# A change to a kernel

A Trainium2 kernel in raw Bass. Each change is traced through the code before it is run; then its result is given, and at the end why.

## The inputs

From the reference program:

~~~python
kernel_name = 'mk_adaln_attn_ffn_d1_seqx_r4_f1e08c'
~~~

The reference program's inputs, by name, type and shape:

~~~text
x: float32 [32, 64, 1024]
itok_B_0_15: int32 [32]
itok_B_0_7: int32 [32]
itok_B_2182_4065: int32 [32]
_lenS: int32 [32]
L0_cond_weights: float32 [16, 64, 64]
L0_attn_scales_q: float32 [8, 4096]
L0_attn_scales_k: float32 [8, 1024]
L0_attn_scales_v: float32 [8, 1024]
L0_attn_scales_o: float32 [32, 1024]
L0_attn_qw_q: int32 [1024, 4096]
L0_attn_qw_k: int32 [1024, 1024]
L0_attn_qw_v: int32 [1024, 1024]
L0_attn_qw_o: int32 [4096, 1024]
L0_cond2_W_sess: float32 [8, 64, 128]
L0_cond2_b_sess: float32 [8, 128]
L0_cond2_W2: float32 [128, 64]
L0_cond2_b2: float32 [64]
L0_ffn_W_base: float32 [1024, 1024]
L0_ffn_b_base: float32 [1024]
L0_ffn_W_router: float32 [8, 1024]
L0_ffn_A: float32 [8, 16, 1024]
L0_ffn_B: float32 [8, 1024, 16]
~~~

## The kernel

This version passes the check below. Parts that the changes do not touch are left out, as marked.

~~~python
import math
from contextlib import ExitStack
import concourse.bass as bass
from concourse import mybir
B, SEQ, H = 32, 64, 1024
TOK = B * SEQ
HD, NH, NKV = 128, 32, 8
REP = NH // NKV
HID, NEXP, RANK = 128, 8, 16
P = 128
KT = H // P
CH = 512
NC = TOK // CH
# ... lines 14 to 27 stand in the diff
P_UP = 2.0 ** 14
TINY = 2.0 ** -100
EXPONENT = 0x7F800000
# ... lines 31 to 37 stand in the diff
    ALU, ACT, X = mybir.AluOpType, mybir.ActivationFunctionType, mybir.AxisListType.X
    MAX = bass.bass_isa.ReduceOp.max
    ds = bass.ds
    ctx = ExitStack()
    with ctx:
        def sb(name, shape, dt):
            return ctx.enter_context(nc.sbuf_tensor(name, shape, dt))
        def pb(name, shape=(P, CH), dt=f32):
            return ctx.enter_context(nc.psum_tensor(name, list(shape), dt))
        def sem(name):
# ... lines 48 to 56 stand in the diff
        ra = work[:, 3072:4096].rearrange("p (s n) -> p s n", s=2)
# ... lines 58 to 72 left out
        small = sb("small", [P, 512], f32)
        misc = sb("misc", [P, 640], f32)
# ... lines 75 to 78 left out
        bits = sb("bits", [P, 16], i32)
        cidx = sb("cidx", [1, B], i32)
# ... lines 81 to 98 stand in the diff
                   wsess_in masks_made wsess_masked onehot_made bias_done bias_ready c2_in small_split small_hi
# ... lines 100 to 103 left out
        S = {n: sem(n) for n in names.split()}
# ... lines 105 to 138 left out
        id32 = small[:, 0:128]
        w2_t = small[:, 128:192]
        b2_t = small[:, 192:256]
        wr_t = small[:, 256:320].rearrange("p (k e) -> p k e", k=KT)
        tri_t = small[:, 320:384]
        row_t = small[:, 384:385]
        tt_t = small[:, 385:393]
        len_t = small[:, 393:409].bitcast(i32)
        seq_t = small[:, 409:441].bitcast(i32)
        ids_t = small[0:NEXP, 441:473].bitcast(i32)
        bias_t = small[:, 473:505]
        bs_t = misc[0:NEXP, 0:128]
# ... lines 151 to 161 left out
        UNIT_SCALE = {u: col(S4 + {"k": 1, "v": 2}.get(u, 0)) for u in UNITS}
# ... lines 163 to 178 left out
        def out_tile(t):
            return t % CT, t // CT
        def small_parts():
# ... lines 182 to 187 stand in the diff
            return cx[e][:, :].rearrange("p (m s) -> p m s", s=SEQ)
# ... lines 189 to 193 left out
        def load_cond(queue, i, odd, c):
            s = queue.value_load(cidx[0:1, ds(i * 2 + odd, 1)], min_val=0, max_val=15)
            queue.dma_start(wc[SEQ * odd:SEQ * (odd + 1), ds(i, 1), SEQ * odd:SEQ * (odd + 1)],
                            cond_w[ds(s, 1), :, :].rearrange("a c d -> c a d")).then_inc(wc_in[c], 16)
        @block.sync
        def _(sp):
# ... lines 200 to 204 left out
            sp.sem_inc(S["ctx_split"], 2)
            sp.sem_inc(S["o_done"], YT)
            sp.sem_inc(S["y_added"], YT)
# ... lines 208 to 222 left out
            def load_piece(g, z):
# ... lines 224 to 229 left out
                if z < QKV_PIECES:
# ... lines 231 to 233 left out
                    rows = 4 * P * half
                    src = qw[rows:rows + 4 * P, ds(col, HD)].rearrange("(k p) n -> p k n", p=P)
                    scale = s[4 * half:4 * half + 4, ds(col, HD)].partition_broadcast(P)
                    shape = "p (k n) -> p k n"
                    sp.dma_start(stage[:, slot, 0, :].bitcast(i32).rearrange(shape, k=4), src).then_inc(staged[slot], 16)
                    sp.dma_start(stage[:, slot, 1, :].rearrange(shape, k=4), scale).then_inc(staged[slot], 16)
                else:
                    half, h = (z - QKV_PIECES) // REP, (z - QKV_PIECES) % REP
                    src = q_o[ds(g * (REP * HD) + h * HD, HD), half * 512:half * 512 + 512]
# ... lines 243 to 248 stand in the diff
                with sp.Fori(CT * c, CT * (c + 1)) as i:
# ... lines 250 to 253 left out
                    load_x(c + 1)
# ... lines 255 to 272 stand in the diff
                if k >= 2:
                    sp.wait_ge(S["wb_read"], k - 1)
                sp.dma_start(work[:, H * (k % 2):H * (k % 2 + 1)], w_base_t[P * k:P * (k + 1), :]).then_inc(wb_in[k % 2], 16)
# ... lines 276 to 278 left out
            load_stats(w_router_t.rearrange("(k p) e -> p k e", p=P), 64, "stats2_in", work)
            load_stats(w2, 64, "stats2_in", work)
# ... lines 281 to 286 stand in the diff
                    sp.dma_start(ws[SEQ * odd:SEQ * (odd + 1), ds(i, 1), :],
                                 w_sess[ds(s, 1), :, :].rearrange("a c d -> c a d")).then_inc(S["wsess_in"], 16)
            sp.wait_ge(S["probs_split"], 2 + 2 * NKV * NC)
            for z in range(WB_PIECES + A_PIECES):
                if z >= 2:
                    sp.wait_ge(S["wf_split"], z - 1)
                dst = wstage[:, z % 2, :]
                if z < A_PIECES:
                    dst = dst.rearrange("p (k n) -> p k n", k=4)
                    src = a_t[CH * z:CH * (z + 1), :].rearrange("(k p) n -> p k n", p=P)
                else:
                    k, n0 = (z - A_PIECES) // 2, 512 * (z % 2)
                    src = w_base_t[P * k:P * (k + 1), n0:n0 + 512]
                sp.dma_start(dst, src).then_inc(wf_in[z % 2], 16)
                if z == 1:
                    sp.wait_ge(S["o_done"], YT + YT * NKV * NC)
                    sp.dma_start(bc_t, b_cat).then_inc(S["bcat_in"], 16)
            sp.wait_ge(S["xf_split"], 2 * NT)
            for n in range(2):
                sp.dma_start(bb[n], b_base[512 * n:512 * (n + 1)].partition_broadcast(P)).then_inc(S["bb_in"], 16)
            for t in range(NT):
# ... lines 308 to 315 stand in the diff
            def over_partitions(ready, count, lo, hi, done):
                gp.wait_ge(S[ready], count)
                gp.partition_all_reduce(top[:, lo:hi], stat[:, lo:hi], P, MAX).then_inc(S[done], 1)
# ... lines 319 to 324 stand in the diff
            over_partitions("stat_x1", 1, T_X1, T_X1 + 1, "top_x1")
            for i in range(NT):
                for kh in range(2):
                    gp.wait_ge(S["src_biased"], 2 * i + kh + 1)
# ... lines 329 to 332 left out
        def _(dve):
# ... lines 334 to 349 left out
            def dequant_split(g, z):
                scale = UNIT_SCALE[UNITS[z // 2]] if z < QKV_PIECES else col(S4 + 3)
# ... lines 352 to 354 left out
            def dequant(g, z):
                dequant_scale(g, z)
                dequant_scale(g, z + 1)
                dequant_split(g, z)
                dequant_split(g, z + 1)
# ... lines 360 to 367 left out
            at = 0
            for n, size in ((T_CW, 512), (T_S4, 256), (T_S4 + 1, 64), (T_S4 + 2, 64), (T_S4 + 3, 256)):
# ... lines 370 to 375 stand in the diff
            def chunk_scale(c):
# ... lines 377 to 382 left out
            dve.wait_ge(S["top_w"], 1)
# ... lines 384 to 389 stand in the diff
                for k in range(KT):
                    n = c * KT + k
# ... lines 392 to 395 left out
                    dve.scalar_tensor_tensor(out=hid[:, 1, k, t], in0=cond_bank(n)[:, :], scalar=col(SH + c),
                                             in1=hid[:, 0, k, t], op0=ALU.mult, op1=ALU.subtract).then_inc(S["cond_split"], 1)
# ... lines 398 to 440 left out
            def rope_write(idx, part):
                u = UNITS[idx]
                if u == "k":
                    return kb[:, part, :].rearrange("p (b s) -> p b s", b=CB)
# ... lines 445 to 457 stand in the diff
                half = HD // 2
                if not isinstance(g, int) or m >= 1:
# ... lines 460 to 467 stand in the diff
                m = 5 * NC * g + (5 * c + roped_index(j))
                a = ra[:, roped_index(j) % 2, :].rearrange("p (b s) -> p b s", b=CB)
                dve.wait_ge(S["rope_hi"], m + 1)
                dve.tensor_tensor(rope_write(j, 1), a, rope_write(j, 0), ALU.subtract).then_inc(S["qk_ready"], 1)
            def v_split(p4):
                g, c = p4
                dve.wait_ge(S["v_hi"], NC * g + (c + 1))
                dve.scalar_tensor_tensor(out=vb[:, 1, :, :].rearrange("p t d -> p (t d)"), in0=pj[V_AT % 2][:, :], scalar=QKV_DOWN,
                                         in1=vb[:, 0, :, :].rearrange("p t d -> p (t d)"), op0=ALU.mult,
                                         op1=ALU.subtract).then_inc(S["proj_read"], 1)
            def soft_shift(g, c, h):
                r = 2 * NC * g + (2 * c + h)
                dve.wait_ge(S["scores_done"], r + 1 + 2)
                dve.wait_ge(S["probs_split"], r + 1)
                dve.scalar_tensor_tensor(out=sm[:, h, :, :], in0=score_bank[h][:, :].rearrange("p (b s) -> p b s", b=CB),
                                         scalar=col(F_SCORE + c), in1=tables(mask_t, CB), op0=ALU.mult,
                                         op1=ALU.add).then_inc(S["masked"], 1)
                dve.wait_ge(S["masked"], r + 1)
                dve.reduce_max(rmax[:, h, :], sm[:, h, :, :], X).then_inc(S["rowmaxed"], 1)
                dve.wait_ge(S["rowmaxed"], r + 1)
                dve.tensor_tensor(sm[:, h, :, :], sm[:, h, :, :], rmax[:, h, :].unsqueeze(2).broadcast_to([P, CB, SEQ]),
                                  ALU.subtract).then_inc(S["shifted"], 1)
            def soft_norm(g, c, h):
                r = 2 * NC * g + (2 * c + h)
                dve.wait_ge(S["exps"], r + 1)
                dve.reduce_sum(rsum[:, h, :], sm[:, h, :, :], X).then_inc(S["summed"], 1)
                dve.wait_ge(S["summed"], r + 1)
                dve.reciprocal(rinv[:, h, :], rsum[:, h, :]).then_inc(S["inverted"], 1)
                dve.wait_ge(S["inverted"], r + 1)
                dve.scalar_tensor_tensor(out=sm[:, h, :, :], in0=sm[:, h, :, :], scalar=P_UP,
                                         in1=rinv[:, h, :].unsqueeze(2).broadcast_to([P, CB, SEQ]), op0=ALU.mult,
                                         op1=ALU.mult).then_inc(S["probs"], 1)
# ... lines 500 to 510 left out
            def ctx_lo(g, c, h):
                r = 2 * NC * g + (2 * c + h)
                for e in range(2):
                    dve.wait_ge(S["ctx_hi"], 4 * NC * g + (4 * c + 2 * h + e + 1))
                    last = dve.scalar_tensor_tensor(out=ctx_dst(h, e, 1), in0=ctx_src(e), scalar=1.0 / P_UP,
                                                    in1=ctx_dst(h, e, 0), op0=ALU.mult, op1=ALU.subtract)
                last.then_inc(S["ctx_split"], 1)
            def x1_max(c, t):
# ... lines 519 to 525 stand in the diff
                    i, half = out_tile(t)
                    dst = y[:, CT * c + i, 512 * half:512 * half + 512]
                    dve.scalar_tensor_tensor(out=dst, in0=banks[t % len(banks)][:, :], scalar=col(F_OUT + c), in1=dst,
# ... lines 529 to 556 stand in the diff
                ctx_lo(g, c, 0)
# ... lines 558 to 606 stand in the diff
                    elif t == 3:
# ... lines 608 to 610 left out
                    elif t == 6:
# ... lines 612 to 621 stand in the diff
                if j == V_AT:
                    v_split((0, 0))
# ... lines 624 to 631 stand in the diff
            group(NKV - 1, last=True).then_inc(S["x1_maxed"], 1)
# ... lines 633 to 720 left out
            for n in range(2 * NT):
                dst = y[:, n // 2, 512 * (n % 2):512 * (n % 2) + 512]
# ... lines 723 to 728 left out
        def _(act):
# ... lines 730 to 733 left out
            def dequant_hi(g, z):
                scale = UNIT_SCALE[UNITS[z // 2]] if z < QKV_PIECES else col(S4 + 3)
                act.wait_ge(S["dq_scaled"], PIECES * g + z + 1)
                act.activation(piece_dst(z), w32[:, z % 2, :], ACT.Copy, scale=scale).then_inc(S["dq_hi"], 1)
            act.wait_ge(S["idx_in"], 32)
            act.wait_ge(S["wc_zero"], 1)
# ... lines 740 to 745 stand in the diff
                    n = c * KT + k
                    act.wait_ge(S["cond_done"], n + 1)
                    act.activation(hid[:, 0, k, CH * c:CH * (c + 1)], cond_bank(n)[:, :], ACT.Copy,
                                   scale=col(SH + c)).then_inc(S["cond_hi"], 1)
                act.wait_ge(S["w_scales_ready"], 1)
# ... lines 751 to 756 stand in the diff
                a = ra[:, roped_index(j) % 2, :].rearrange("p (b s) -> p b s", b=CB)
                u = UNITS[j]
                dst = kb[:, 0, :].rearrange("p (b s) -> p b s", b=CB) if u == "k" else qb[:, u // 2, 0, :, u % 2, :]
                act.wait_ge(S["rope_sum"], m + 1)
                act.wait_ge(S["scores_done"], 2 * NC * g + 2 * c + 2)
                act.activation(dst, a, ACT.Copy).then_inc(S["rope_hi"], 1)
            def v_hi(p4):
                g, c = p4
                act.wait_ge(S["proj_done"], NU * NC * g + (NU * c + V_AT + 1))
                act.wait_ge(S["pv_done"], 2 * NC * g + 2 * c + 2)
                act.activation(vb[:, 0, :, :].rearrange("p t d -> p (t d)"), pj[V_AT % 2][:, :], ACT.Copy,
                               scale=QKV_DOWN).then_inc(S["v_hi"], 1)
            def exps(g, c, h):
                act.wait_ge(S["shifted"], 2 * NC * g + (2 * c + h + 1))
                act.activation(sm[:, h, :, :], sm[:, h, :, :], ACT.Exp).then_inc(S["exps"], 1)
            def prob_hi(g, c, h):
# ... lines 773 to 775 left out
                act.activation(pp[:, 0, :], sm[:, h, :, :].rearrange("p b s -> p (b s)"), ACT.Copy).then_inc(S["probs_hi"], 1)
            def ctx_hi(g, c, h):
                r = 2 * NC * g + (2 * c + h)
                act.wait_ge(S["pv_done"], r + 1 + 2)
# ... lines 780 to 857 stand in the diff
            act.wait_ge(S["bias_ready"], 1)
            act.wait_ge(S["h2_scale_ready"], 1)
            def wf_hi(z):
                act.wait_ge(wf_in[z % 2], 16 * (z // 2 + 1))
                act.activation(wf_dst(z, 0), wstage[:, z % 2, :], ACT.Copy, scale=wf_scale(z)).then_inc(S["wf_hi"], 1)
            def source_hi(i):
                for kh in range(2):
                    act.wait_ge(S["src_ready"], 2 * i + kh + 1)
                    act.activation(source_dst(i, kh, 0), src_tmp[i % 2][kh].rearrange("p (k t) -> p k t", k=4),
                                   ACT.Copy).then_inc(S["xf_hi"], 1)
# ... lines 868 to 898 left out
        def _(pe):
            mm = nc.tensor.matmul
# ... lines 901 to 912 left out
            def project(p4, j):
# ... lines 914 to 923 stand in the diff
                        for k in range(KT):
                            for lw, lh in PARTS:
                                last = mm(bank[:, P * i:P * (i + 1)], hid[:, lw, k, CH * c + P * i:CH * c + P * (i + 1)],
                                          w_qkv[:, j, lh, k, :], start=(k == 0 and (lw, lh) == (0, 0)),
                                          stop=(k == KT - 1 and (lw, lh) == (1, 0)))
                else:
                    for k in range(KT):
                        for lw, lh in PARTS:
# ... lines 932 to 940 stand in the diff
                                  kb[:, lk, SEQ * b:SEQ * (b + 1)], start=(lq, lk) == (0, 0), stop=(lq, lk) == (1, 0))
                last.then_inc(S["scores_done"], 1)
# ... lines 943 to 950 left out
            def weigh_values(g, c, h):
# ... lines 952 to 954 left out
                pe.wait_ge(S["ctx_split"], r + 2)
                for j in range(CT):
                    for lv, lp in PARTS:
                        for e in range(2):
                            rows = slice(SEQ * e, SEQ * (e + 1))
                            last = mm(ctx_columns(e, j), vb[rows, lv, j, :],
                                      pt[rows, lp, j, :].rearrange("k (h s) -> k h s", h=2),
                                      start=(lv, lp) == (0, 0), stop=(lv, lp) == (1, 0))
# ... lines 963 to 979 stand in the diff
                    n0 = 512 * half
                    for h in range(REP):
                        for lc, lw in PARTS:
                            last = mm(banks[t % len(banks)][:, :], cb[:, lc, h, P * i:P * (i + 1)], w_out[:, h, lw, n0:n0 + 512],
                                      start=(h == 0 and (lc, lw) == (0, 0)), stop=(h == REP - 1 and (lc, lw) == (1, 0)))
                    last.then_inc(S["o_done"], 1)
# ... lines 986 to 994 stand in the diff
                    project(ahead, 2)
                weigh_values(g, c, 0)
                transpose_probs(g, c, 1)
                if ahead:
# ... lines 999 to 1006 stand in the diff
            def group(g, last=False):
                for c in range(NC):
                    step(g, c, (g, c + 1) if c + 1 < NC else (None if last else (g + 1, 0)),
                         early=last and c == NC - 2, scored=last and c == NC - 1)
            pe.wait_ge(S["consts_in"], 64)
# ... lines 1012 to 1022 stand in the diff
                for e in range(2):
                    rows = slice(SEQ * e, SEQ * (e + 1))
                    if i == 0 and e == 1:
                        pe.wait_ge(S["y_added"], YT * NC * NKV + YT)
# ... lines 1027 to 1031 left out
            def sources(i):
                pe.wait_ge(S["h2_split"], 4 * (i + 1))
                for kh in range(2):
                    if i:
                        pe.wait_ge(S["src_biased"], 2 * (i - 1) + kh + 1)
                    for kk in range(4):
                        for e in range(2):
                            k = 4 * kh + kk
                            at = SEQ * (2 * kk + e)
# ... lines 1041 to 1103 left out
def kernel(x, itok_B_0_15, itok_B_0_7, itok_B_2182_4065, _lenS, L0_cond_weights, L0_attn_scales_q,
# ... lines 1105 to 1110 left out
    def lay(a):
        return np.ascontiguousarray(np.asarray(a))
# ... lines 1113 to 1120 left out
    arrays = {
        "x_d": lay(x).reshape(TOK, H),
        "cond_d": lay(itok_B_0_15).reshape(1, B),
        "ids_d": lay(np.broadcast_to(np.asarray(itok_B_0_7), (NEXP, B))),
# ... lines 1125 to 1131 stand in the diff
        "wb_d": lay(np.asarray(L0_ffn_W_base).T), "bb_d": lay(L0_ffn_b_base),
        "wr_d": lay(np.asarray(L0_ffn_W_router).T),
# ... lines 1134 to 1146 left out
~~~

## The check

Each version is built for the chip and then run in the instruction-level simulator with its race detector on. The run must end, and the outputs must be finite and agree with the reference within bounds. A version can fail by a data race, a semaphore race, a deadlock, NaN or inf, wrong values, a read of memory that it has not written, or a refusal by the build. The simulator fills memory that was never written with NaN and refuses most reads of bytes that still belong to an earlier tile. The race detector takes semaphore waits and drains, with what follows from them, as order. Queue order serves between TensorE's matmuls and transposes, except in the row-tile case below; on another engine it does not order a compute instruction's write after an earlier compute instruction's read, whatever the distance. It also counts as data races, when nothing orders them, two engines on one PSUM bank and 32-partition quadrant, reads included; two matmuls from different row tiles of one tiling mode into one bank and quadrant; and two Pool instructions in which different Q7 cores both read or both write the same 16 partitions, the cores being counted from each operand's start partition. A wait on an engine's compute instruction covers its earlier compute instructions. Most reads of SBUF or PSUM bytes last written under another tensor's name are refused, padding included.

## Change 1, to the kernel above

~~~diff
--- before.py
+++ after.py
@@ -14,14 +14,18 @@
 CB = CH // SEQ
 CT = CH // P
 NT = TOK // P
-UNITS = ("k", 0, 1, 2, "v", 3)
-NU = len(UNITS)
+UNITS = ("k", 0, 1, "v", 2, 3)
+NU, NI = 4, 2
 V_AT = UNITS.index("v")
+NKT = NI * KT
+NADD = NI * (KT - 1)
 ROPED = [u for u in UNITS if u != "v"]
 WO_PIECES = 2 * REP
 QKV_PIECES = 2 * NU
 PIECES = WO_PIECES + QKV_PIECES
+INT_PIECES = 2 * NI
 YT = 2 * CT
+TILES_FIRST = 4
 W_BITS = 11
 H_BITS = 14
 QKV_DOWN = 2.0 ** -26
@@ -31,7 +35,7 @@
 WB_STATS = KT
 WB_PIECES = 2 * KT
 A_PIECES = 2
-def build(nc, x, cond_rep, ids_rep, seq_rep, len_rep, cond_w, s_q, s_k, s_v, s_o, q_q, q_k, q_v, q_o,
+def build(nc, x, cond_rep, ids_rep, seq_rep, len_rep, cond_w, s_q, s_q_cols, s_k, s_v, s_o, q_q, q_k, q_v, q_o,
           w_sess, b_sess, w2, b2, w_base_t, b_base, w_router_t, a_t, b_cat,
           rope_cos, rope_sin, neg_mask, ident16, ident32, row_of, t_of, tri, out):
     f32, f16, i32 = mybir.dt.float32, mybir.dt.float16, mybir.dt.int32
@@ -48,9 +52,17 @@
             return ctx.enter_context(nc.semaphore(name))
         y = sb("y", [P, NT, H], f32)
         hid = sb("hid", [P, 2, KT, TOK], f16)
-        wts = sb("wts", [P, 2 * KT * P * NU + 2 * REP * H], f16)
-        w_qkv = wts[:, 0:2 * KT * P * NU].rearrange("p (u l k n) -> p u l k n", u=NU, l=2, k=KT)
-        w_out = wts[:, 2 * KT * P * NU:].rearrange("p (h l n) -> p h l n", h=REP, l=2)
+        QKV_END = 2 * KT * P * NU
+        INT_END = QKV_END + KT * P * NI
+        ACC_END = INT_END + 2 * CH * NI
+        wts = sb("wts", [P, ACC_END + 2 * REP * H], f16)
+        w_qkv = wts[:, 0:QKV_END].rearrange("p (u l k n) -> p u l k n", u=NU, l=2, k=KT)
+        w_int = wts[:, QKV_END:INT_END].rearrange("p (u k n) -> p u k n", u=NI, k=KT)
+        acc = wts[:, INT_END:ACC_END].bitcast(f32).rearrange("p (u n) -> p u n", u=NI)
+        w_out = wts[:, ACC_END:].rearrange("p (h l n) -> p h l n", h=REP, l=2)
+        int_stage = sb("int_stage", [P, CH], i32)
+        int_raw = sb("int_raw", [P, NI * KT], f32)
+        int_scale = sb("int_scale", [P, NI * KT], f32)
         work = sb("work", [P, 5632], f32)
         stage = work[:, 0:2048].rearrange("p (s w n) -> p s w n", s=2, w=2)
         w32 = work[:, 2048:3072].rearrange("p (s n) -> p s n", s=2)
@@ -81,18 +93,19 @@
         sidx = sb("sidx", [1, B], i32)
         raw = hid[:, :, :, :].bitcast(f32).rearrange("p l k t -> p (l k t)")
         wc = cb[:, :, :, :].bitcast(f32).rearrange("p a h c -> p (a h c)").rearrange("p (i d) -> p i d", i=NT)
+        tile_buf = [small[:, 0:CH], misc[:, 0:CH]]
         pj = [pb("pj0"), pb("pj1")]
         sa, sbk, ex = pb("sa"), pb("sbk"), pb("ex")
         tp = pb("tp", (P, 2, CT, P), f16)
         cx = [pb("cx0"), pb("cx1")]
         score_bank = [sbk, sa]
-        out_bank = [ex, sa, sbk, pj[0]]
-        early_bank = [ex, pj[0], pj[1], cx[0]]
+        out_bank = [ex, sa, sbk]
+        early_bank = [ex, cx[0], cx[1]]
         names = """consts_in idx_in stats_in stats2_in wc_zero
                    stat_w stat_x stat_c2 stat_wb stat_x1 top_w top_x top_c2 top_wb top_x1
                    scal w_scales_ready h_scale_ready scales_ready
                    cond_done cond_hi cond_split
-                   dq_scaled dq_hi w_ready
+                   dq_scaled dq_hi w_ready int_in int_ready int_raw_in int_scaled kt_done kt_read added acc_read
                    proj_done proj_read rope_sum rope_hi qk_ready v_hi
                    scores_done masked rowmaxed shifted exps summed inverted probs probs_hi probs_split
                    tp_done pt_copied pv_done ctx_hi ctx_split o_done y_added wb_read
@@ -182,6 +195,12 @@
             return ((lambda part: w2h[:, part, :], w2_t, col(SC2 + 2)),
                     (lambda part: wrh[:, part, :, :].rearrange("p k e -> p (k e)"), small[:, 256:320], col(SC2 + 1)))
         cond_banks = [pj[0], pj[1], ex, cx[0], cx[1], sa, sbk]
+        def tile_bank(n, first):
+            return (ex, cx[0])[n % 2] if first else pj[n % 2]
+        def tiles_at(t):
+            if t == 0:
+                return range(0, TILES_FIRST + 2)
+            return range(min(NKT, TILES_FIRST + 2 * t), min(NKT, TILES_FIRST + 2 * t + 2))
         def cond_bank(n):
             return cond_banks[n % len(cond_banks)]
         def ctx_src(e):
@@ -243,6 +262,17 @@
                     scale = s_o[ds(g * REP + h, 1), half * 512:half * 512 + 512].rearrange("a n -> (a n)").partition_broadcast(P)
                     sp.dma_start(stage[:, slot, 0, :].bitcast(i32), src).then_inc(staged[slot], 16)
                     sp.dma_start(stage[:, slot, 1, :], scale).then_inc(staged[slot], 16)
+            def load_int(g, p):
+                if not isinstance(g, int) or p:
+                    sp.wait_ge(S["int_ready"], INT_PIECES * g + p)
+                rows = 4 * P * (p % 2)
+                sp.dma_start(int_stage[:, :].rearrange("p (k n) -> p k n", k=4),
+                             q_q[rows:rows + 4 * P, ds(g * (REP * HD) + (REP - NI + p // 2) * HD, HD)]
+                             .rearrange("(k p) n -> p k n", p=P)).then_inc(S["int_in"], 16)
+            def load_int_scales(g):
+                if not isinstance(g, int):
+                    sp.wait_ge(S["int_scaled"], g)
+                sp.dma_start(int_raw[:, :], s_q_cols[:, ds(g * (NI * KT), NI * KT)]).then_inc(S["int_raw_in"], 16)
             sp.wait_ge(S["idx_in"], 32)
             sp.wait_ge(S["wc_zero"], 1)
             for c in range(NC):
@@ -255,18 +285,18 @@
                 if c == 0:
                     load_piece(0, 0)
                     load_piece(0, 1)
+                    load_int_scales(0)
+                load_int(0, c)
             for dst, src in ((cos_t, rope_cos), (sin_t, rope_sin), (mask_t, neg_mask), (id16, ident16)):
                 sp.dma_start(dst[:, :], src).then_inc(S["consts_in"], 16)
-            for z in range(2, 2 * NU):
-                load_piece(0, z)
-            for dst, src in ((b2_t, b2.partition_broadcast(P)), (w2_t, w2), (bs_t, b_sess), (ids_t, ids_rep),
-                             (len_t, len_rep), (seq_t, seq_rep), (row_t, row_of), (tt_t, t_of), (tri_t, tri),
-                             (id32, ident32), (wr_t, w_router_t.rearrange("(k p) e -> p k e", p=P))):
-                sp.dma_start(dst, src).then_inc(S["c2_in"], 16)
-            for z in range(2 * NU, PIECES):
+            for z in range(2, PIECES):
                 load_piece(0, z)
             with sp.Fori(1, NKV) as g:
                 for z in range(PIECES):
+                    if z == QKV_PIECES:
+                        load_int_scales(g)
+                        for p in range(INT_PIECES):
+                            load_int(g, p)
                     load_piece(g, z)
             sp.wait_ge(S["dq_scaled"], PIECES * NKV)
             for k in range(WB_STATS):
@@ -281,6 +311,10 @@
             load_stats(w_sess.rearrange("s (q c) d -> (s q) (c d)", q=16), 512, "stats2_in", work)
             load_stats(b_sess.rearrange("s (q d) -> (s q) d", q=16), 8, "stats2_in", work)
             sp.wait_ge(S["qk_ready"], len(ROPED) * NKV * NC)
+            for dst, src in ((b2_t, b2.partition_broadcast(P)), (w2_t, w2), (bs_t, b_sess), (ids_t, ids_rep),
+                             (len_t, len_rep), (seq_t, seq_rep), (row_t, row_of), (tt_t, t_of), (tri_t, tri),
+                             (id32, ident32), (wr_t, w_router_t.rearrange("(k p) e -> p k e", p=P))):
+                sp.dma_start(dst, src).then_inc(S["c2_in"], 16)
             with sp.Fori(0, NT) as i:
                 for odd in range(2):
                     s = sp.value_load(sidx[0:1, ds(i * 2 + odd, 1)], min_val=0, max_val=7)
@@ -308,8 +342,7 @@
                 sp.wait_ge(S["result"], 2 * (t + 1))
                 sp.dma_start(out[P * t:P * (t + 1), :], y[:, t, :]).then_inc(S["stored"], 16)
             sp.wait_ge(S["stored"], 16 * NT)
-        FIRST_PIECES = ((0,), (), (), (2, 4))
-        LATE_PIECES = (6, 8, 10)
+        FIRST_PIECES = ((0,), (), (), (2,))
         @block.gpsimd
         def _(gp):
             gp.memset(wc, 0.0).then_inc(S["wc_zero"], 1)
@@ -319,6 +352,16 @@
             over_partitions("stat_w", 1, T_CW, T_S4 + 4, "top_w")
             for c in range(NC):
                 over_partitions("stat_x", c + 1, T_X + c, T_X + c + 1, "top_x")
+            with gp.Fori(0, NC * NKV) as s:
+                for n in range(NKT):
+                    i, k = n // KT, n % KT
+                    if k == 0:
+                        continue
+                    a = (KT - 1) * i + k - 1
+                    gp.wait_ge(S["kt_read"], NKT * s + (n + 1))
+                    if k > 1:
+                        gp.wait_ge(S["added"], NADD * s + a)
+                    gp.tensor_tensor(acc[:, i, :], acc[:, i, :], tile_buf[a % 2], ALU.add).then_inc(S["added"], 1)
             over_partitions("stat_wb", 1, T_WB, T_WB + 1, "top_wb")
             over_partitions("stat_c2", 1, T_A, T_W2 + 1, "top_c2")
             over_partitions("stat_c2", 1, T_WS, T_BS + 1, "top_c2")
@@ -370,6 +413,11 @@
                 last = absmax(stat[:, n:n + 1], raw[:, at:at + size])
                 at += size
             last.then_inc(S["stat_w"], 1)
+            def scale_ints(g):
+                dve.wait_ge(S["int_raw_in"], 16 * g + 16)
+                if not isinstance(g, int):
+                    dve.wait_ge(S["kt_read"], NKT * NC * g)
+                dve.tensor_scalar(int_scale[:, :], int_raw[:, :], UNIT_SCALE[0], None, ALU.mult).then_inc(S["int_scaled"], 1)
             def chunk_max(c):
                 dve.wait_ge(x_in[c], 16)
                 absmax(stat[:, T_X + c:T_X + c + 1], y[:, CT * c:CT * (c + 1), :].rearrange("p i n -> p (i n)")).then_inc(S["stat_x"], 1)
@@ -384,6 +432,7 @@
             link(dve.tensor_copy(col(M, 4), top[:, T_S4:T_S4 + 4]))
             pow2(S4, IS4, col(M, 4), 4, 0, W_BITS).then_inc(S["w_scales_ready"], 1)
             dve.wait_ge(S["w_scales_ready"], 1)
+            scale_ints(0)
             chunk_max(0)
             chunk_scale(0)
             for c in range(NC):
@@ -445,13 +494,17 @@
                 return qb[:, u // 2, part, :, u % 2, :]
             def rope(p4, j):
                 g, c = p4
-                n = NU * NC * g + (NU * c + j)
                 m = 5 * NC * g + (5 * c + roped_index(j))
-                bank = pj[j % 2]
+                if j < NU:
+                    bank, ready, count = pj[j % 2], "proj_done", NU * NC * g + (NU * c + j + 1)
+                    read, read_count = "proj_read", count
+                else:
+                    bank, ready, count = acc[:, j - NU, :], "added", NADD * NC * g + (NADD * c + (KT - 1) * (j - NU + 1))
+                    read, read_count = "acc_read", NI * NC * g + (NI * c + j - NU + 1)
                 a = ra[:, roped_index(j) % 2, :].rearrange("p (b s) -> p b s", b=CB)
                 b = rb[:, :].rearrange("p (b s) -> p b s", b=CB)
                 src = bank[:, :].rearrange("p (b s) -> p b s", b=CB)
-                dve.wait_ge(S["proj_done"], n + 1)
+                dve.wait_ge(S[ready], count)
                 if not isinstance(g, int) or m >= 2:
                     dve.wait_ge(S["qk_ready"], m - (1 if roped_index(j) else 0))
                 dve.tensor_tensor(a, src, tables(cos_t, CB), ALU.mult)
@@ -460,8 +513,8 @@
                     dve.wait_ge(S["rope_sum"], m)
                 dve.tensor_tensor(b[0:half], src[half:HD], sin_t[half:HD, :].unsqueeze(1).broadcast_to([half, CB, SEQ]), ALU.mult)
                 dve.tensor_tensor(b[half:HD], src[0:half], sin_t[0:half, :].unsqueeze(1).broadcast_to([half, CB, SEQ]),
-                                  ALU.mult).then_inc(S["proj_read"], 1)
-                dve.wait_ge(S["proj_read"], n + 1)
+                                  ALU.mult).then_inc(S[read], 1)
+                dve.wait_ge(S[read], read_count)
                 dve.tensor_tensor(a, a, b, ALU.add).then_inc(S["rope_sum"], 1)
             def rope_split(p4, j):
                 g, c = p4
@@ -519,7 +572,7 @@
                 dve.wait_ge(S["y_added"], YT * NC * (NKV - 1) + (YT * c + t + 1 + YT))
                 i, half = out_tile(t)
                 return absmax(x1max[:, YT * c + t:YT * c + t + 1], y[:, CT * c + i, 512 * half:512 * half + 512])
-            def add_out(g, c, between, last=False):
+            def add_out(g, c, ahead, between, last=False):
                 banks = early_bank if last and c == NC - 2 else out_bank
                 for t in range(YT):
                     dve.wait_ge(S["o_done"], YT * NC * g + (YT * c + t + 1 + YT))
@@ -529,28 +582,33 @@
                                              op0=ALU.mult, op1=ALU.add).then_inc(S["y_added"], 1)
                     if last and t:
                         x1_max(c, t - 1)
+                    if ahead and t in ROPE_AFTER:
+                        j = NU + ROPE_AFTER.index(t)
+                        rope(ahead, j)
+                        rope_split(ahead, j)
                     between(t)
                 if last:
                     return x1_max(c, YT - 1)
             dve.wait_ge(S["consts_in"], 64)
+            ROPE_AFTER = (2, 6)
             def step(g, c, ahead, extra, between, last=False):
                 if ahead or not last:
                     soft_shift(g, c, 0)
-                    soft_shift(g, c, 1)
-                    soft_norm(g, c, 0)
-                    soft_norm(g, c, 1)
                 if ahead:
                     rope(ahead, 0)
+                if ahead or not last:
+                    soft_norm(g, c, 0)
                 prob_split(g, c, 0)
+                soft_shift(g, c, 1)
                 if ahead:
                     rope_split(ahead, 0)
                     extra(0)
-                    rope(ahead, 1)
+                soft_norm(g, c, 1)
                 pt_copy(g, c, 0)
-                if ahead:
-                    rope_split(ahead, 1)
                 prob_split(g, c, 1)
                 if ahead:
+                    rope(ahead, 1)
+                    rope_split(ahead, 1)
                     extra(1)
                     rope(ahead, 2)
                 pt_copy(g, c, 1)
@@ -558,49 +616,35 @@
                 if ahead:
                     rope_split(ahead, 2)
                     extra(2)
-                    rope(ahead, 3)
+                    v_split(ahead)
+                    extra(3)
                 ctx_lo(g, c, 1)
-                if ahead:
-                    rope_split(ahead, 3)
-                    extra(3)
-                    v_split(ahead)
-                    extra(4)
-                    rope(ahead, 5)
-                    rope_split(ahead, 5)
-                    extra(5)
                 if last and c == NC - 2:
                     soft_shift(g, c + 1, 0)
-                return add_out(g, c, between, last)
+                return add_out(g, c, ahead, between, last)
             def group(g, last=False):
                 def nothing(j):
                     pass
-                def wo(j):
-                    if j >= 3:
-                        dequant(g, QKV_PIECES + 2 * (j - 3))
                 def wo_between(t):
-                    if t == 0:
-                        dequant(g, PIECES - 2)
-                def nxt(j):
-                    if j >= 3:
-                        dequant(g + 1, 2 * (j - 3))
+                    if t < 2:
+                        dequant(g, PIECES - REP + 2 * t)
                 def nxt_between(t):
-                    if t in (0, 3):
-                        dequant(g + 1, 6 if t == 0 else 8)
-                def nxt_last(j):
-                    if j == 2:
-                        dequant(g + 1, 10)
+                    if t in (0, 1, 4, 5):
+                        dequant(g + 1, 2 * (0, 1, 4, 5).index(t))
+                def scales(j):
+                    if j == 1:
+                        scale_ints(g + 1)
+                def wo_next(t):
+                    if t in (4, 5):
+                        dequant(g + 1, QKV_PIECES + 2 * (t - 4))
                 def wb_stats(j):
                     k = REP * (c - 1) + j
                     if j < REP:
                         dve.wait_ge(wb_in[k % 2], 16 * (k // 2 + 1))
                         absmax(stat[:, T_WBS + k:T_WBS + k + 1], work[:, H * (k % 2):H * (k % 2 + 1)]).then_inc(S["wb_read"], 1)
                 def soft_between(t):
-                    if t == 0:
-                        soft_shift(g, NC - 1, 1)
-                    elif t == 1:
+                    if t == 1:
                         soft_norm(g, NC - 1, 0)
-                    elif t == 2:
-                        soft_norm(g, NC - 1, 1)
                 def small_between(t):
                     if t == 0:
                         small_stats()
@@ -612,10 +656,11 @@
                         mask_sessions()
                 for c in range(NC):
                     ahead = (g, c + 1) if c + 1 < NC else (None if last else (g + 1, 0))
-                    extra = wo if c == 0 else wb_stats if last and c in (1, 2) else nothing
-                    if not last and c >= 2:
-                        extra = (nxt, nxt_last)[c - 2]
-                    between = wo_between if c == 0 else nxt_between if (c == 2 and not last) else small_between if last and c == 3 else soft_between if last and c == 2 else nothing
+                    extra = wb_stats if last and c in (1, 2) else scales if not last and c == 3 else nothing
+                    if last:
+                        between = (wo_between, nothing, soft_between, small_between)[c]
+                    else:
+                        between = (wo_between, nothing, nxt_between, wo_next)[c]
                     end = step(g, c, ahead, extra, between, last)
                 return end
             for j in range(NU):
@@ -624,8 +669,12 @@
                 else:
                     rope((0, 0), j)
                     rope_split((0, 0), j)
-                if j < len(LATE_PIECES):
-                    dequant(0, LATE_PIECES[j])
+                if j < 3:
+                    dequant(0, 4 + 2 * j)
+            for j in range(NU, NU + NI):
+                rope((0, 0), j)
+                rope_split((0, 0), j)
+            dequant(0, PIECES - REP - 2)
             score_factors()
             with dve.Fori(0, NKV - 1) as g:
                 group(g)
@@ -740,6 +789,10 @@
             for c in range(ACT_CHUNKS):
                 with act.Fori(CT * c, CT * (c + 1)) as i:
                     load_cond(act, i, 1, c)
+            def int_piece(g, p):
+                act.wait_ge(S["int_in"], 16 * INT_PIECES * g + 16 * (p + 1))
+                act.activation(w_int[:, p // 2, 4 * (p % 2):4 * (p % 2) + 4, :].rearrange("p k n -> p (k n)"), int_stage[:, :],
+                               ACT.Copy, bias=-8.0).then_inc(S["int_ready"], 1)
             for c in range(NC):
                 act.wait_ge(S["h_scale_ready"], c + 1)
                 for k in range(KT):
@@ -751,6 +804,7 @@
                 for z in FIRST_PIECES[c]:
                     dequant_hi(0, z)
                     dequant_hi(0, z + 1)
+                int_piece(0, c)
             def rope_hi(p4, j):
                 g, c = p4
                 m = 5 * NC * g + (5 * c + roped_index(j))
@@ -780,78 +834,104 @@
                 act.wait_ge(S["o_done"], YT * NC * g + YT * c + YT)
                 for e in range(2):
                     act.activation(ctx_dst(h, e, 0), ctx_src(e), ACT.Copy, scale=1.0 / P_UP).then_inc(S["ctx_hi"], 1)
-            def step(g, c, ahead, extra, after, scored=False):
-                if not scored:
+            def read_tile(p4, n):
+                g, c = p4
+                i, k = n // KT, n % KT
+                first = isinstance(g, int) and g == c == 0
+                a = (KT - 1) * i + k - 1
+                if n == 0:
+                    act.wait_ge(S["int_scaled"], g + 1)
+                act.wait_ge(S["kt_done"], NKT * NC * g + (NKT * c + n + 1))
+                if k == 0:
+                    dst = acc[:, i, :]
+                    if not first:
+                        act.wait_ge(S["acc_read"], NI * NC * g + (NI * c + i - 1))
+                else:
+                    dst = tile_buf[a % 2]
+                    if not first or a >= 2:
+                        act.wait_ge(S["added"], NADD * NC * g + (NADD * c + a - 1))
+                act.activation(dst, tile_bank(n, first)[:, :], ACT.Copy, scale=int_scale[:, n:n + 1]).then_inc(S["kt_read"], 1)
+            def step(g, c, ahead, extra, tail, last=False):
+                if ahead or not last:
                     exps(g, c, 0)
-                    exps(g, c, 1)
                 prob_hi(g, c, 0)
+                exps(g, c, 1)
                 if ahead:
                     rope_hi(ahead, 0)
                     extra(0)
-                    rope_hi(ahead, 1)
                 prob_hi(g, c, 1)
                 if ahead:
+                    rope_hi(ahead, 1)
                     extra(1)
                     rope_hi(ahead, 2)
                 ctx_hi(g, c, 0)
                 if ahead:
                     extra(2)
-                    rope_hi(ahead, 3)
+                    v_hi(ahead)
                 ctx_hi(g, c, 1)
-                if ahead:
-                    extra(3)
-                    v_hi(ahead)
-                    extra(4)
-                    rope_hi(ahead, 5)
-                    extra(5)
-                after()
+                if last and c == NC - 2:
+                    exps(g, c + 1, 0)
+                for t in range(YT):
+                    if ahead:
+                        for n in tiles_at(t):
+                            read_tile(ahead, n)
+                        if t - 1 in (2, 6):
+                            rope_hi(ahead, NU + (2, 6).index(t - 1))
+                    if t:
+                        tail(t - 1)
+                tail(YT - 1)
             def group(g, last=False):
                 def nothing(j=0):
                     pass
-                def wo(j):
-                    if j >= 3:
-                        if j == 3:
-                            act.wait_ge(S["o_done"], YT * NC * g + YT)
-                        dequant_hi(g, QKV_PIECES + 2 * (j - 3))
-                        dequant_hi(g, QKV_PIECES + 2 * (j - 3) + 1)
-                def wo_after():
-                    for z in (PIECES - 2, PIECES - 1):
-                        dequant_hi(g, z)
-                def next_unit(j):
-                    act.wait_ge(S["proj_done"], NU * NC * g + (NU * (NC - 1) + j + 1))
-                    dequant_hi(g + 1, 2 * j)
-                    dequant_hi(g + 1, 2 * j + 1)
-                def nxt(j):
-                    if j >= 3:
-                        next_unit(j - 3)
-                def nxt_after():
-                    for j in (3, 4):
-                        next_unit(j)
-                def nxt_last(j):
-                    if j == 2:
-                        next_unit(5)
-                def exps_after():
-                    exps(g, NC - 1, 0)
-                    exps(g, NC - 1, 1)
-                def small_after():
-                    act.wait_ge(S["scales_ready"], 1)
-                    for dst, src, scale in small_parts():
-                        act.activation(dst(0), src, ACT.Copy, scale=scale).then_inc(S["small_hi"], 1)
+                def pair(g, z):
+                    dequant_hi(g, z)
+                    dequant_hi(g, z + 1)
+                def wo_tail(t):
+                    if t == 0:
+                        act.wait_ge(S["o_done"], YT * NC * g + YT)
+                    if t < 2:
+                        pair(g, PIECES - REP + 2 * t)
+                def next_int(p):
+                    act.wait_ge(S["kt_done"], NKT * NC * g + (NKT * (NC - 1) + KT * (p // 2 + 1)))
+                    int_piece(g + 1, p)
+                def nxt_tail(t):
+                    if t in (0, 1, 4, 5):
+                        j = (0, 1, 4, 5).index(t)
+                        act.wait_ge(S["proj_done"], NU * NC * g + (NU * (NC - 1) + j + 1))
+                        pair(g + 1, 2 * j)
+                    if t == YT - 1:
+                        next_int(0)
+                def ints(j):
+                    next_int(j + 1)
+                def wo_next(t):
+                    if t in (4, 5):
+                        act.wait_ge(S["o_done"], YT * NC * g + (YT * (NC - 1) + YT + CT))
+                        pair(g + 1, QKV_PIECES + 2 * (t - 4))
+                def small_tail(t):
+                    if t == YT - 1:
+                        act.wait_ge(S["scales_ready"], 1)
+                        for dst, src, scale in small_parts():
+                            act.activation(dst(0), src, ACT.Copy, scale=scale).then_inc(S["small_hi"], 1)
                 for c in range(NC):
                     ahead = (g, c + 1) if c + 1 < NC else (None if last else (g + 1, 0))
-                    extra = wo if c == 0 else nothing
-                    if not last and c >= 2:
-                        extra = (nxt, nxt_last)[c - 2]
-                    after = wo_after if c == 0 else nxt_after if (c == 2 and not last) else small_after if last and c == 3 else exps_after if last and c == 2 else nothing
-                    step(g, c, ahead, extra, after, scored=last and c == NC - 1)
+                    if last:
+                        step(g, c, ahead, nothing, (wo_tail, nothing, nothing, small_tail)[c], last)
+                    else:
+                        step(g, c, ahead, ints if c == 3 else nothing, (wo_tail, nothing, nxt_tail, wo_next)[c])
             for j in range(NU):
                 if j == V_AT:
                     v_hi((0, 0))
                 else:
                     rope_hi((0, 0), j)
-                if j < len(LATE_PIECES):
-                    dequant_hi(0, LATE_PIECES[j])
-                    dequant_hi(0, LATE_PIECES[j] + 1)
+                if j < 3:
+                    dequant_hi(0, 4 + 2 * j)
+                    dequant_hi(0, 5 + 2 * j)
+                for n in range(4 * j, 4 * j + 4):
+                    read_tile((0, 0), n)
+            for j in range(NU, NU + NI):
+                rope_hi((0, 0), j)
+            for z in (PIECES - REP - 2, PIECES - REP - 1):
+                dequant_hi(0, z)
             with act.Fori(0, NKV - 1) as g:
                 group(g)
             group(NKV - 1, last=True)
@@ -914,10 +994,10 @@
                 g, c = p4
                 n = NU * NC * g + (NU * c + j)
                 pe.wait_ge(S["w_ready"], PIECES * g + 2 * (j + 1))
-                if not isinstance(g, int) or NU * (NC * g + c) + j >= 2:
+                if j >= 2:
                     pe.wait_ge(S["proj_read"], n - 1)
-                if j == 0 and not (isinstance(g, int) and g == c == 0):
-                    pe.wait_ge(S["y_added"], YT * NC * g + YT * c)
+                elif not (isinstance(g, int) and g == c == 0):
+                    pe.wait_ge(S["kt_read"], NKT * NC * g + (NKT * c + j - 1))
                 bank = pj[j % 2]
                 if UNITS[j] == "v":
                     for i in range(CT):
@@ -932,9 +1012,23 @@
                             last = mm(bank[:, :], w_qkv[:, j, lw, k, :], hid[:, lh, k, CH * c:CH * (c + 1)],
                                       start=(k == 0 and (lw, lh) == (0, 0)), stop=(k == KT - 1 and (lw, lh) == (1, 0)))
                 last.then_inc(S["proj_done"], 1)
+            def project_tile(p4, n):
+                g, c = p4
+                i, k = n // KT, n % KT
+                first = isinstance(g, int) and g == c == 0
+                if k % 4 == 0:
+                    pe.wait_ge(S["int_ready"], INT_PIECES * g + (2 * i + k // 4 + 1))
+                if n >= 2:
+                    pe.wait_ge(S["kt_read"], NKT * NC * g + (NKT * c + n - 1))
+                elif not first:
+                    pe.wait_ge(S["proj_read"], NU * NC * g + (NU * c + n + 3))
+                bank = tile_bank(n, first)
+                mm(bank[:, :], w_int[:, i, k, :], hid[:, 0, k, CH * c:CH * (c + 1)], start=True, stop=False)
+                mm(bank[:, :], w_int[:, i, k, :], hid[:, 1, k, CH * c:CH * (c + 1)], start=False,
+                   stop=True).then_inc(S["kt_done"], 1)
             def scores(g, c, h, early=False):
                 pe.wait_ge(S["qk_ready"], 5 * NC * g + (5 * c + (3, 5)[h]))
-                pe.wait_ge(S["y_added"], YT * NC * g + YT * c + (0 if early else (YT - 1, YT - 2)[h]))
+                pe.wait_ge(S["y_added"], YT * NC * g + YT * c + (0 if early else (YT - 2, YT)[h]))
                 for b in range(CB):
                     for lq, lk in PARTS:
                         last = mm(score_bank[h][:, SEQ * b:SEQ * (b + 1)], qb[:, h, lq, b, :, :].rearrange("p h s -> p (h s)"),
@@ -963,17 +1057,17 @@
                 last.then_inc(S["pv_done"], 1)
             def project_out(g, c, ahead, early=False):
                 banks = early_bank if early else out_bank
-                pe.wait_ge(S["ctx_split"], 2 * NC * g + (2 * c + 2 + 2))
                 for t in range(YT):
+                    if ahead:
+                        for n in tiles_at(t):
+                            if t or n >= TILES_FIRST:
+                                project_tile(ahead, n)
+                    if t == 0:
+                        pe.wait_ge(S["ctx_split"], 2 * NC * g + (2 * c + 2 + 2))
                     if t % CT == 0:
                         pe.wait_ge(S["w_ready"], PIECES * g + (QKV_PIECES + REP * (1 + t // CT)))
-                    if t == 1 and early:
-                        scores(*ahead, 1, early=True)
-                        pe.wait_ge(S["proj_read"], NU * NC * g + NU * (c + 2))
-                    elif t == 1:
+                    if t == 1 and not early:
                         pe.wait_ge(S["masked"], 2 * NC * g + (2 * c + 2))
-                    if t == 3 and ahead and not early:
-                        pe.wait_ge(S["proj_read"], NU * NC * g + (NU * (c + 1) + V_AT + 1))
                     if t == 0 or t >= len(banks):
                         pe.wait_ge(S["y_added"], YT * NC * g + (YT * c + YT + (t - len(banks) + 1 if t else -1)))
                     i, half = out_tile(t)
@@ -986,9 +1080,10 @@
             def step(g, c, ahead, early=False, scored=False):
                 if not scored:
                     scores(g, c, 0)
-                    scores(g, c, 1)
                 if ahead:
                     project(ahead, 0)
+                scores(g, c, 1)
+                if ahead:
                     project(ahead, 1)
                 transpose_probs(g, c, 0)
                 if ahead:
@@ -999,8 +1094,8 @@
                     project(ahead, 3)
                 weigh_values(g, c, 1)
                 if ahead:
-                    project(ahead, 4)
-                    project(ahead, 5)
+                    for n in range(TILES_FIRST):
+                        project_tile(ahead, n)
                 if early:
                     scores(*ahead, 0, early=True)
                 project_out(g, c, ahead, early)
@@ -1012,11 +1107,13 @@
             pe.wait_ge(S["cond_split"], NC * KT)
             for j in range(NU):
                 project((0, 0), j)
+                for n in range(4 * j, 4 * j + 4):
+                    project_tile((0, 0), n)
             with pe.Fori(0, NKV - 1) as g:
                 group(g)
             group(NKV - 1, last=True)
             pe.wait_ge(S["onehot_made"], 1)
-            pe.wait_ge(S["y_added"], YT * NC * NKV + YT - 3)
+            pe.wait_ge(S["y_added"], YT * NC * NKV + YT - 1)
             mm(ex[:, 0:B], bs_t, hot_t, start=True, stop=True).then_inc(S["bias_done"], 1)
             pe.wait_ge(S["wsess_masked"], 1)
             def hidden2(i):
@@ -1125,7 +1222,9 @@
         "seq_d": lay(np.broadcast_to(np.asarray(itok_B_2182_4065), (P, B))),
         "len_d": lay(np.repeat(np.asarray(_lenS).reshape(NT, 2).T, SEQ, axis=0)),
         "cw_d": lay(L0_cond_weights),
-        "sq_d": lay(L0_attn_scales_q), "sk_d": lay(L0_attn_scales_k), "sv_d": lay(L0_attn_scales_v),
+        "sq_d": lay(L0_attn_scales_q),
+        "sqc_d": lay(np.asarray(L0_attn_scales_q).reshape(KT, NKV, REP, HD)[:, :, REP - NI:].transpose(3, 1, 2, 0)).reshape(HD, -1),
+        "sk_d": lay(L0_attn_scales_k), "sv_d": lay(L0_attn_scales_v),
         "so_d": lay(L0_attn_scales_o),
         "qq_d": lay(L0_attn_qw_q), "qk_d": lay(L0_attn_qw_k), "qv_d": lay(L0_attn_qw_v), "qo_d": lay(L0_attn_qw_o),
         "wse_d": lay(L0_cond2_W_sess), "bse_d": lay(L0_cond2_b_sess), "w2_d": lay(L0_cond2_W2), "b2_d": lay(L0_cond2_b2),
~~~

### Trace

1. Hunks in order.
 - Constants: `UNITS = ("k",0,1,"v",2,3)`, NU=4, NI=2, V_AT=3, NKT=16, NADD=14, PIECES=16, INT_PIECES=4.
 - `build` gains `s_q_cols`. `wts` is re-cut into `w_qkv`, `w_int`, `acc`, `w_out`; new `int_stage`, `int_raw`, `int_scale`.
 - `tile_buf` lies on `small` and `misc`; `out_bank` and `early_bank` have three banks; new semaphores and `tile_bank`/`tiles_at`.
 - SP: `load_int`, `load_int_scales`; the c2 loads move behind `qk_ready`.
 - Pool: an add loop into `acc`. DVE: `scale_ints`, `rope` from `acc`, reordered `step`. ACT: `int_piece`, `read_tile`, reordered `step`. PE: `project_tile` and new waits. Host: `sqc_d`.

2. Space. QKV_END = 2·8·128·4 = 8192, INT_END = 10240, ACC_END = 12288 f16. The old QKV area was 2·8·128·6 = 12288, so `wts` keeps its size and `w_out` its place. New tensors cost 2048+64+64 = 2176 B per partition. The other allocations are partly left out, so the total cannot be formed; a residual risk remains.

3. Arithmetic. `int_piece` stores q−8 in f16, exact for small integers. Tile k is w_int·(hid hi + hid lo), and `scale=int_scale[:, n:n+1]` is per output row, that is per HD column. `sqc_d` is reshaped (KT,NKV,REP,HD), cut to heads 2 and 3, then transposed to (HD,NKV,NI,KT); column g·16+i·8+k equals g·16+n. `UNIT_SCALE[0]` is the q scale, so `acc` has the scale the bank had. The columns `(REP-NI+p//2)*HD` agree. Numbers hold.

4. Operand legality. Pool adds SBUF to SBUF. `rope` now has two SBUF inputs: `src[half:HD]` with `sin_t[half:HD]`, both at partition 64, and the other pair both at 0. The Trainium skill's VectorE page warns about inputs starting in different quadrants; these do not. A Copy with a column scale and PSUM input was already in `cond_hi`; the added bias is an immediate.

5. Can ACT overwrite a `tile_buf` still being added? a runs 0..6 for i=0 and 7..13 for i=1. Slot a%2 waits `added >= 14s+a-1`, meaning adds up to a−2 are done. Across steps a=13 uses slot 1 and the next a=0 slot 0, waiting 14s−1, which is the add of a=12. Closed. Pool's read waits `kt_read >= 16s+n+1`; its accumulating add waits `added >= 14s+a` for k>1. At k=1 it needs only ACT's k=0 copy, which the same `kt_read` covers.

6. `acc` reuse: k=0, i=0 waits `acc_read >= 2s-1`, the first rope read of step s−1; i=1 waits 2s. The increment sits on the last reader of `src`. `rope` waits `added` 14s+7 for j=4 and 14s+14 for j=5. These match.

7. PSUM pj banks.
 - Tile n=0 waits `proj_read` 4s+3 (j=2 read from pj0); n=1 waits 4s+4 (v read from pj1). n≥2 waits `kt_read` 16s+n−1, which is tile n−2.
 - The next `project` j=0 waits 16s−1 (tile 14), j=1 waits 16s (tile 15).
 - Exception: step (0,0) puts tiles in ex/cx0, so is pj0 read before `project((0,1),0)`? `scores(g,c,0)` stands before it and waits `qk_ready` 3, after rope j=2. pj1 is covered by `scores(...,1)` at 5, after `v_split` on DVE.
 - ex and cx0: `project(ahead,0/1)` waits for `kt_read` 15 and 16 before project_out or weigh_values writes them.

8. Output banks: t→ex, sa, sbk. sbk's last is t=5, count 8s+6 = `YT-2`; sa's last is t=7, count 8s+8 = `YT`; ex's last is t=6, count 8s+7, which t=0 waits. t≥3 waits for t−3. `masked` 2s+2 before t=1 frees sa and sbk. The early step uses ex, cx0, cx1 after `ctx_split`, and leaves sa/sbk alone while scores(…,0) sits in sbk. The final mm into ex waits 263, which is tile 6 of the last step.

9. Removed waits. `y_added` at project j=0 and the `proj_read` waits in project_out guarded pj0/pj1 as output banks; neither list contains them now.

10. Deadlock in a step. DVE: shift 0, rope 0, norm 0, prob_split 0, shift 1, rope_split 0. ACT: exps 0, prob_hi 0, exps 1, rope_hi 0. PE: scores 0, project 0, scores 1. Each need precedes. `v_hi(ahead)` now stands before `ctx_hi(…,1)`: it needs `pv_done` 2s+4, weigh_values(…,1), which waits `ctx_split` 2s+3 from `ctx_lo(…,0)`, placed before `v_split` on DVE. No cycle.

11. Deadlock in `add_out`. `tiles_at`: t=0 gives 0..5, t=1 6,7, … t=5 14,15, then none. rope j=4 at t=2 needs tile 7, read at ACT t=1. Its rope_hi comes at ACT t=3 after tiles 10,11, issued by PE after o(2), before the `y_added` wait. DVE's dequant at t=0 needs ACT's tail(0), after tiles 6,7, which need no later DVE work. At c=3, tail(4) follows tiles 14,15, which PE issues right after o(4). These run.

12. Weight refill. `next_int(p)` waits `kt_done` 64g+48+8·(p//2+1), so old tiles are finished. SP loads pieces 0..7 (consumed at c=2, t 0,1,4,5), then scales, then int pieces; pieces 8..11 are used at c=3, t=4,5 and 12..15 at the next c=0. `scale_ints(g+1)` waits `kt_read` 64(g+1), all reads of group g, done in c=2. Startup: SP at chunk c waits `int_ready` c, needing no load that SP issues later. First dequants 0,2,4,6,8,10 then 12,14 cover 16 pieces.

13. `small`/`misc` shared with c2 data. The c2 DMAs follow `qk_ready` 5·8·4=160, implying the last rope and so all adds. Is c2_in awaited only in the last group? Its waits, and the rest of `misc`, are in lines left out; nothing printed consumes those bytes before `small_between` at the last c=3, after DVE's own `added` wait.

14. Last group: c=2 runs soft_shift(3,0), exps in ACT before its t loop, soft_norm at t=1; c=3 skips exactly those and runs h=1. wb_stats gets j=0..3 at c=1,2, which is k=0..7. Pool leaves its loop during c=2, before `top_wb`/`top_c2` are reached.

15. Weighing: no fault followed to a failure. The riskiest new access is `tile_buf` over `small`/`misc`, closed by `sp.wait_ge(S["qk_ready"], len(ROPED) * NKV * NC)` ahead of the c2 loads. What stays open is space and the unseen c2 waits. The version is expected to pass.

Verdict before the run: it passes the check (chance of passing: 77 in 100).

### Result

The version deadlocked.

~~~text
DeadlockException: Deadlock detected!
simulate(): machine quiescent with 15 timeline(s) still parked — deadlock:
  Core 0: PE waits for ACT, ACT waits for DVE, DVE waits for PE.
  The program has branches, so an instruction said to be still to come may never run.
  Core 0: PE is stuck at I-8500 (Matmult, kernel.py:1026): kt_read (Sem130) is 496 and must be >= 497. ACT I-4221 (Activation, kernel.py:853) would add 1, but comes 2 instructions after I-4217, where ACT is stuck; 15 more instructions would add to it.
  Core 0: ACT is stuck at I-4217 (Activation, kernel.py:825): shifted (Sem142) is 62 and must be >= 63. DVE I-2322 (TensorTensor, kernel.py:541) would add 1, but comes 3 instructions after I-2317, where DVE is stuck; 1 more instruction would add to it.
  Core 0: DVE is stuck at I-2317 (EventSemaphore, just before kernel.py:535): scores_done (Sem139) is 64 and m
~~~

## Trying a fix

The stall is in the last group (g=7), step c=2. PE's 497 = 448 + 48 + 2 - 1: `project_tile((7, 3), 2)` waits for ACT's read of tile 0. ACT's 63 is `exps(7, 3, 0)`, which the change put before the tile reads, so it waits for the shift in `soft_shift(7, 3, 0)`. DVE has `scores_done` at 64. The message is cut there, but r=62 gives a need of 65. That increment belongs to `scores(*ahead, 0, early=True)`, which PE issues only after `for n in range(TILES_FIRST)`. The new tile loop ahead of the early scores closes the cycle. Two tiles fit in the two pj banks; the third cannot. A repair can let PE issue the early scores before tile 2. Moving them ahead of the loop keeps the ACT and DVE orders and their counts.

~~~diff
--- before.py
+++ after.py
@@ -1094,9 +1094,9 @@
                     project(ahead, 3)
                 weigh_values(g, c, 1)
+                if early:
+                    scores(*ahead, 0, early=True)
                 if ahead:
                     for n in range(TILES_FIRST):
                         project_tile(ahead, n)
-                if early:
-                    scores(*ahead, 0, early=True)
                 project_out(g, c, ahead, early)
             def group(g, last=False):
~~~

The early scores need `qk_ready` 158 from `rope_split(ahead, 2)` and `y_added` 248 from step c=1, neither behind a tile read. Then the shift, `exps` and the read of tile 0 can follow. They write `sbk`, while the tiles use the pj banks, and no count or space changes. Groups 0 to 6 evidently ran. The risk is a second fault in the tail of the last group, or a race that the deadlock hid, since some waits there are left out. Chance of passing: 83 in 100.

The patched version passed the check.

The run confirms that issuing the early scores before the first four tiles ends the deadlock; the patched version was not run on a chip. It cures the fault and adds no wait, giving up only that those tiles go first in that one step. The forecast's "neither behind a tile read" is too wide: `qk_ready` 158 and `y_added` 248 rest on reads of earlier tiles, though on none of the tiles for (7, 3).

## Why change 1 failed

The rule comes from the code and the message: an engine does not pass its own blocked wait, so work queued behind a wait cannot be what that wait depends on. A chip would be harmed too, by a hang (not run). The Trainium skill's page on debugging hangs names an unsatisfiable set of semaphore waits as a usual cause, and its TensorE page keeps matmuls in program order. Before the change there were no tiles between the projections and the early scores, so the order of PE's queue did no harm.

The trace in hindsight. Step 14 went wrong. It noted "soft_shift(3,0), exps in ACT before its t loop" and checked only which halves are skipped or run. It assumed that the scores feeding them were already issued, and did not set PE's `step` beside ACT's. Its "Pool leaves its loop during c=2" is also false for this version: the last turn of that loop adds the tiles for (7, 3), which ACT never reads. Step 15's expectation of a pass fell with it.

Steps 10 and 11 traced only the ordinary step, where ACT enters its tile loop without waiting for new scores, so their "No cycle" and "These run" do not extend to the early step. Step 8 mentioned the early step but looked only at banks.

In the first passing kernel the early scores also followed the projections. There the projections needed only DVE and ACT work placed before the early `soft_shift` and `exps_after`. That order stopped being harmless once ACT's tile reads came after the early `exps`.

To carry over. When a change adds a bank-recycled producer and consumer to a pipelined step, trace the special-case step separately. Check that no engine must pass the recycled wait before issuing the work that the consumer's engine waits for first.
